# A change to a kernel

A Trainium2 kernel in raw Bass. Each change is traced through the code before it is run; then its result is given, and at the end why.

## The inputs

The reference program's inputs, by name, type and shape:

~~~text
x: float32 [16, 128, 128]
ctx_1024: float32 [16, 77, 128]
fside_BxSxS2_0: float32 [16, 128, 77]
mask_BxSxS2_ik1: int32 [16, 128, 77]
mask_BxS2_bf0: bool [16, 77]
mask_BxS2_bk0: bool [16, 77]
g_xattn: float32 [4]
g_ffn: float32 [4]
L0_xattn_wq_k: float32 [128, 128]
L0_xattn_wq_b: float32 [128]
L0_xattn_wk_k: float32 [128, 128]
L0_xattn_wk_b: float32 [128]
L0_xattn_wv_k: float32 [128, 128]
L0_xattn_wv_b: float32 [128]
L0_xattn_wo_k: float32 [128, 128]
L0_xattn_wo_b: float32 [128]
L0_ffn_gate_w: float32 [8, 128]
L0_ffn_w1: float32 [8, 128, 128]
L0_ffn_w2: float32 [8, 128, 128]
L1_xattn_Wq: float32 [128, 128]
L1_xattn_bq: float32 [128]
L1_xattn_Wk: float32 [128, 128]
L1_xattn_bk: float32 [128]
L1_xattn_Wv: float32 [128, 128]
L1_xattn_bv: float32 [128]
L1_xattn_Wo: float32 [128, 128]
L1_xattn_bo: float32 [128]
L1_ffn_router_w: float32 [8, 128]
L1_ffn_router_b: float32 [8]
L1_ffn_w1: float32 [8, 128, 512]
L1_ffn_b1: float32 [8, 512]
L1_ffn_w2: float32 [8, 512, 128]
L1_ffn_b2: float32 [8, 128]
L1_ffn_gamma: float32 [128]
L1_ffn_beta: float32 [128]
L2_xattn_Wq: float32 [128, 1024]
L2_xattn_bq: float32 [1024]
L2_xattn_Wk: float32 [128, 1024]
L2_xattn_bk: float32 [1024]
L2_xattn_Wv: float32 [128, 1024]
L2_xattn_bv: float32 [1024]
L2_xattn_Wo: float32 [1024, 128]
L2_xattn_bo: float32 [128]
L2_ffn_w1: float32 [512, 128]
L2_ffn_b1: float32 [512]
L2_ffn_w2: float32 [128, 512]
L2_ffn_b2: float32 [128]
L3_xattn_ln_g: float32 [128]
L3_xattn_ln_b: float32 [128]
L3_xattn_Wq: float32 [128, 512]
L3_xattn_Wkv: float32 [128, 1024]
L3_xattn_Wo: float32 [512, 128]
L3_ffn_Wr: float32 [128, 8]
L3_ffn_W1: float32 [8, 128, 512]
L3_ffn_b1: float32 [8, 512]
L3_ffn_W2: float32 [8, 512, 128]
L3_ffn_b2: float32 [8, 128]
~~~

## The kernel

This version passes the check below. Parts that the changes do not touch are left out, as marked.

~~~python
from contextlib import ExitStack
import concourse.bass as bass
from concourse import mybir
F32 = mybir.dt.float32
BF16 = mybir.dt.bfloat16
F16 = mybir.dt.float16
FP8 = mybir.dt.float8e4
U8 = mybir.dt.uint8
I32 = mybir.dt.int32
ALU = mybir.AluOpType
ACT = mybir.ActivationFunctionType
AXX = mybir.AxisListType.X
NB, S, D, K2 = 16, 128, 128, 77
EPS = 1e-5
NEG1 = -1.0e30
NEG3 = -3.3e38
CAP = 256
THR = 0.9
C_L0BQ, C_L0BK, C_L1BQ, C_L1BK, C_L1FB1, C_L2BQ, C_L2BK, C_L2FB1, C_L3FB1, C_LNG, C_LNB = (
    0, 1, 2, 3, 4, 8, 16, 24, 28, 60, 61)
NCOLS = 62
R_L2FB2, R_L0BV, R_L0BO, R_L1BV, R_L1BO, R_L1FB2, R_L2BV, R_L2BO, R_L3FB2 = (
    128 * i for i in (0, 1, 2, 3, 4, 5, 6, 14, 15))
NROWS = 128 * 23
KF_ID, KF_HM, KF_VM, KF_TRI, KF_IOTA, KF_MH = 0, 128, 144, 152, 216, 224
NKF = 228
KB_ID, KB_NEG, KB_ONE, KB_SEL, KB_M8, KB_T8 = 0, 128, 512, 640, 1256, 1384
NKB = 1512
INS = [
    ("kf", (128, NKF), F32), ("kb", (128, NKB), BF16), ("cols", (128, NCOLS), F32), ("rows", (92, 32), F32),
    ("gates", (128, 8), F32), ("gb", (128, 256), F32), ("mrow", (1, 2 * NB * K2), U8),
    ("x", (128, NB, D), F32), ("ctxT", (128, NB * K2), F32), ("fside", (128, NB, K2), F32),
    ("mask", (128, NB, K2), I32), ("w0", (128, 4, 128), F32), ("w1", (128, 4, 128), F32),
# ... lines 34 to 37 left out
    ("w3q", (128, 512), F32), ("w3kv", (128, 1024), F32), ("w3o", (128, 4, 128), F32),
    ("b2e", (8, 128), F32), ("wr3", (128, 8), F32), ("f3w1", (128, 8, 512), F32), ("f3w2", (128, 8, 4, 128), F32),
]
class Item:
    def __init__(self, name, stages, deps=()):
        self.name, self.stages, self.deps = name, stages, deps
def build(nc, I, out):
    ctx = ExitStack()
    with ctx:
        def sb(name, shape, dt=F32):
            return ctx.enter_context(nc.sbuf_tensor(name, shape, dt))
        def sem(name):
            return ctx.enter_context(nc.semaphore(name))
        queues = {q: [] for q in ("pe", "act", "dve", "pool", "sp")}
        done_sem = {q: sem(f"s_{q}") for q in ("pe", "act", "dve", "pool")}
        count = {q: 0 for q in queues}
        seen = {q: {} for q in queues}
        def wait(q, *tokens):
            for t in tokens:
                if t is None:
                    continue
                if isinstance(t, list):
                    wait(q, *t)
                    continue
                s, v = t
                if seen[q].get(id(s), 0) < v:
                    seen[q][id(s)] = v
                    queues[q].append(lambda e, s=s, v=v: e.wait_ge(s, v))
        def op(q, fn, *tokens):
            wait(q, *tokens)
            count[q] += 1
            queues[q].append(lambda e: fn(e).then_inc(done_sem[q], 1))
            return (done_sem[q], count[q])
        def quiet(q, fn, *tokens):
            wait(q, *tokens)
            queues[q].append(fn)
        def dma(dst, src, name, *tokens):
            wait("sp", *tokens)
            s = sem(name)
            queues["sp"].append(lambda e: e.dma_start(dst, src).then_inc(s, 16))
            return (s, 16)
        kf = sb("kf_s", [128, NKF])
        kb = sb("kb_s", [128, NKB], BF16)
        cols = sb("cols_s", [128, NCOLS])
        l0bqs = sb("l0bqs", [128, 1])
        rows = sb("rows_s", [92, 32])
        rtmp = sb("rtmp", [92, 2, 32])
        r16 = sb("r16", [4, 32], F16)
        rsplit = sb("rsplit", [92, 3, 32], BF16)
        rows3 = sb("rows3", [3, NROWS], BF16)
        gates = sb("gates_s", [128, 8])
        gt = sb("gt", [128, 8])
        gb = sb("gb_s", [128, 2, 128])
        gbs = sb("gbs", [128, 2, 128])
        mrow = sb("mrow_s", [1, 2, NB * K2], BF16)
        X = sb("X", [128, NB, D])
        ctxT = sb("ctxT_s", [128, NB * K2 + 4])
        R1 = sb("R1", [128, 4096])
        fside = R1[:, 0:1232].rearrange("p (b k) -> p b k", b=NB)
        maski = R1[:, 1232:2464].bitcast(I32).rearrange("p (b k) -> p b k", b=NB)
        nm = R1[:, 2464:3080].bitcast(BF16).rearrange("p (b k) -> p b k", b=NB)
        f3w1 = R1[:, :].rearrange("p (e f) -> p e f", e=8)
        R2 = sb("R2", [128, 4096])
        f0w1 = R2[:, 0:1024].rearrange("p (e f) -> p e f", e=8)
        f0w2 = R2[:, 1024:2048].rearrange("p (e f) -> p e f", e=8)
        w0 = R2[:, 2048:2560].rearrange("p (a n) -> p a n", a=4)
        w1 = R2[:, 2560:3072].rearrange("p (a n) -> p a n", a=4)
        f1w1 = R2[:, 3072:3584]
        f1w2 = R2[:, 3584:4096].rearrange("p (a n) -> p a n", a=4)
        f3w2 = R2[:, :].rearrange("p (e a n) -> p e a n", e=8, a=4)
        w2 = sb("w2_s", [128, 3, 1024])
        w2o = sb("w2o_s", [128, 8, 128])
        f2w1 = sb("f2w1_s", [128, 512])
        f2w2 = sb("f2w2_s", [128, 4, 128])
        f2w2q = sb("f2w2q", [128, 4, 128], FP8)
        w3q = sb("w3q_s", [128, 512])
        w3kv = sb("w3kv_s", [128, 1024])
        w3o = sb("w3o_s", [128, 4, 128])
        gate0 = sb("gate0_s", [128, 8])
        wr3 = sb("wr3_s", [128, 8])
        qT = sb("qT", [128, 2, 8, 256])
        kT = sb("kT", [128, 2464])
        KD = [v.rearrange("p (j b a k) -> p j b a k", j=8, b=2, a=2) for v in (kT[:, :], R1[:, 0:2464])]
        V = sb("V", [128, 2, 2, 1024])
        KM = kT[:, :].rearrange("p (s h k) -> p s h k", s=2, h=16)
        VB = V[:, :, :, :].rearrange("p s b n -> p (s b n)")[:, 0:2880].rearrange(
            "p (s a c n) -> p s a c n", s=4, a=2, c=5)
        NXN = 6
        xn = sb("xn", [128, NXN, 2, 128])
        xnT = sb("xnT", [128, 4, 512])
        st = sb("st", [128, NB, 6])
        mv = sb("mv", [128, NB, 2])
        vv = sb("vv", [128, NB, 2])
        rs = sb("rs", [128, NB])
        NP = 3
        P = sb("P", [128, NP, 640])
        mx = sb("mx", [128, 4, 8])
        kk = sb("kk", [128, 2, K2])
        sm = sb("sm", [128, 8, 8])
        rec = sb("rec", [128, 8, 8])
        PT = sb("PT", [128, 2, 8, 128])
        O = sb("O", [128, 3, 512])
        oT = sb("oT", [128, 4, 4, 128])
        hT = sb("hT", [128, 2, 4, 512])
        mrow8 = hT[0:1, 0, 0:2, :].rearrange("p a n -> p (a n)")[:, 0:616].bitcast(U8).rearrange(
            "p (a n) -> p a n", a=2)
        h8 = sb("h8", [128, 2, 4, 512], FP8)
        o16 = sb("o16", [128, 2, 4, 128], F16)
        lg = sb("lg", [128, NB, 8])
        pr = sb("pr", [128, NB, 8])
        rt = sb("rt", [128, 2, 4, 8])
        h8f = h8[:, :, :, :].rearrange("p i a n -> p (i a n)").bitcast(F32)
        bef = h8f[:, 0:256].rearrange("p (t i j) -> p t i j", t=4, i=8)
        beq = h8f[:, 256:512].rearrange("p (t i j) -> p t i j", t=4, i=8)
        ksel = sb("ksel", [128, NB, 8])
        RR = sb("RR", [128, NB, 8])
        RT = h8f[:, 512:640]
        cmpo = h8f[:, 640:1024].rearrange("p (a n) -> p a n", a=3)
        lo = sb("lo", [128, 1])
        thr = sb("thr", [128, 3])
        cf = sb("cf", [128, 3])
        cb = sb("cb", [128, 3], BF16)
        md = sb("md", [128, 1])
        q0 = sb("q0", [128, 4])
        SP = ctx.enter_context(nc.psum_tensor("SP", [128, 4, 512], F32))
        BK = ctx.enter_context(nc.psum_tensor("BK", [128, 4, 512], F32))
        ident = kf[:, KF_ID:KF_ID + 128]
        identb = kb[:, KB_ID:KB_ID + 128]
        oneb = kb[:, KB_ONE:KB_ONE + 128]
        bank_free = [None] * 4
        turn = [0]
        def bank():
            i = turn[0] % 4
            turn[0] += 1
            t = bank_free[i]
            bank_free[i] = "taken"
            assert t != "taken"
            return i, t
        L = {}
        dst = {"kf": kf[:], "kb": kb[:], "cols": cols[:], "rows": rows[:], "gates": gates[:],
               "gb": gb[:].rearrange("p a n -> p (a n)"),
               "mrow": mrow8.rearrange("p a n -> p (a n)"), "ctxT": ctxT[:, 0:NB * K2], "fside": fside, "mask": maski,
               "w0": w0, "w1": w1, "gate0": gate0[:], "f0w1": f0w1, "f0w2": f0w2, "f1w1": f1w1, "f1w2": f1w2,
# ... lines 181 to 187 left out
        for n in ("gates", "mask", "fside"):
            L[n] = dma(dst[n], I[n], "d_" + n)
        b2e = sb("b2e", [8, 128])
        dst["b2e"] = b2e[:]
        REST = ("b2e", "mrow", "gate0", "gb", "f0w1", "f0w2", "w1", "f1w1", "f1w2", "w2", "w2o", "f2w1", "f2w2", "w3q",
                "w3kv", "w3o", "wr3")
        for n in REST:
            L[n] = (sem("d_" + n), 16)
        def load_rest():
            for n in REST:
                queues["sp"].append(lambda e, n=n: e.dma_start(dst[n], I[n]).then_inc(L[n][0], 16))
        def xload(t):
            return L["x0"] if t < 2 else L["x1"]
# ... lines 201 to 205 left out
        T = {}
        def prep_rows():
# ... lines 208 to 214 left out
            for k in range(3):
                T_rows.append(dma(rows3[k:k + 1, 0:NROWS].rearrange("a (p n) -> a p n", n=32),
                                  rsplit[:, k, :], f"d_rows{k}", t))
            T["gt"] = op("act", lambda e: e.activation(gt[:], gates[:], ACT.Tanh), L["gates"])
            T["nm"] = op("pool", lambda e: e.tensor_scalar(nm, maski, -1.0, 1.0, ALU.mult, ALU.add), L["mask"])
        def prep_mrow():
            op("pool", lambda e: e.tensor_scalar(mrow[:, 0, :], mrow8[:, 0, :], NEG1, None, ALU.mult), L["mrow"])
            T["mrow"] = op("pool", lambda e: e.tensor_scalar(mrow[:, 1, :], mrow8[:, 1, :], -NEG3, NEG3, ALU.mult, ALU.add))
            hT_free[0] = (T["mrow"],)
        def prep_vm():
            for i in range(4):
                T["vm"] = op("pool", lambda e, i=i: e.tensor_copy(
                    VB[:, i, :, :, 64:72],
                    kf[:, KF_VM:KF_VM + 8].unsqueeze(1).unsqueeze(1).broadcast_to([128, 2, 5, 8])), L["kf"])
        def prep_f():
            T["gbs"] = op("pool", lambda e: e.tensor_scalar(gbs[:], gb[:], gt[:, 5:6], None, ALU.mult), T["gt"], L["gb"])
            T["f2q"] = op("pool", lambda e: e.tensor_copy(f2w2q[:], f2w2[:], saturate=False), L["f2w2"])
        XT = {}
# ... lines 233 to 252 left out
            def apply():
                for i, t in enumerate(tiles):
                    tt = op("dve", lambda e, i=i, t=t: e.tensor_scalar(
                        dsts[i], src[i], mv[:, t, 0:1], rs[:, t:t + 1], ALU.subtract, ALU.mult), tp, *free)
                return tt
# ... lines 258 to 260 left out
        def xn_slots(n):
            starts = [(xn_turn[0] + k) % NXN for k in range(NXN)]
            a = next(a for a in starts if a + n <= NXN and "taken" not in xn_free[a:a + n])
            xn_turn[0] = a + n
            fr = xn_free[a:a + n]
            for i in range(a, a + n):
                xn_free[i] = "taken"
            return a, fr
        xt_turn = [0]
        xt_free = [None] * 4
        def xt_slot():
            i = next(i for i in range(xt_turn[0], xt_turn[0] + 4) if xt_free[i % 4] != "taken") % 4
            xt_turn[0] = i + 1
            t = xt_free[i]
            xt_free[i] = "taken"
            return i, t
        def to_T(src, n, tok, affine=False, dst=None):
# ... lines 278 to 284 left out
            if dst is not None:
                te = op("act", lambda e: e.copy(dst, BK[:, bk, 0:128 * n]), tp)
                bank_free[bk] = te
                return None, te, tp
            s, sfr = xt_slot()
            if affine:
                te = op("act", lambda e: e.activation(xnT[:, s, 0:128 * n], BK[:, bk, 0:128 * n], ACT.Identity,
                                                      bias=cols[:, C_LNB:C_LNB + 1], scale=cols[:, C_LNG:C_LNG + 1]),
                        tp, sfr, L["cols"])
            else:
                te = op("act", lambda e: e.copy(xnT[:, s, 0:128 * n], BK[:, bk, 0:128 * n]), tp, sfr)
            bank_free[bk] = te
            return s, te, tp
        def mms(out_ap, pairs, first, *tokens, last_quiet=False, start=True):
            n = len(pairs)
            for i, (a, b) in enumerate(pairs):
                f = (lambda e, a=a, b=b, i=i: e.matmul(out_ap, a, b, start=(start and i == 0), stop=(i == n - 1),
                                                       skip_group_check=True))
                if i < n - 1 or last_quiet:
                    quiet("pe", f, *tokens)
                else:
                    t = op("pe", f, *tokens)
            return None if last_quiet else t
        CFG = [
# ... lines 309 to 317 left out
        def head_at(c, bk2, j):
            return bk2 * 4 + j
        def nop():
            pass
        def prep_item(c, p):
            l, H, dh, nblk = c["l"], c["H"], c["dh"], c["nblk"]
            HD = H * dh
# ... lines 325 to 335 left out
            def s0():
                a, fr = xn_slots(1)
                w["xn"] = a
                w["t"] = ln([X[:, t, :] for t in (t0, t1)], [xn[:, a, i, :] for i in range(2)], [t0, t1],
                            [(XT[c["step"], t],) for t in (t0, t1)], double=(l == 3), free=fr)
            def s0b():
                w["t"] = w["t"]()
            def s1():
                a = w["xn"]
                w["s"], w["t"], tp = to_T([xn[:, a, i, :] for i in range(2)], 2, w["t"], affine=(l == 3))
                xn_free[a] = tp
            def s2():
# ... lines 348 to 350 left out
                for j0 in range(0, nblk, 2):
                    nj = min(2, nblk - j0)
                    bk, bf = bank()
                    for j in range(j0, j0 + nj):
                        tq = mms(BK[:, bk, 256 * (j - j0):256 * (j - j0) + 256],
                                 [(Wq[:, 128 * j:128 * j + 128], xnT[:, s, 0:256])], True, w["t"], bf, *lw)
                    for j in range(j0, j0 + nj):
                        src = BK[:, bk, 256 * (j - j0):256 * (j - j0) + 256]
                        d = qT[:, sl, j, :]
                        if l == 0:
                            te = op("act", lambda e, d=d, src=src: e.activation(
                                d, src, ACT.Identity, bias=l0bqs[:, 0:1], scale=8 ** -0.5), tq, T_bqs, *fr)
                        elif cq is None:
                            te = op("act", lambda e, d=d, src=src: e.copy(d, src), tq, *fr)
                        else:
                            te = op("act", lambda e, d=d, src=src, j=j: e.activation(
                                d, src, ACT.Identity, bias=cols[:, cq + j:cq + j + 1]), tq, L["cols"], *fr)
                    bank_free[bk] = te
                xt_free[s] = tq
                w["tq"] = te
                for j0 in range(0, nblk if l > 1 else 0, 3):
                    nj = min(3, nblk - j0)
                    bk, bf = bank()
                    for j in range(j0, j0 + nj):
                        tk = mms(BK[:, bk, 154 * (j - j0):154 * (j - j0) + 154],
                                 [(Wk[:, 128 * j:128 * j + 128], ctxT[:, 154 * p:154 * p + 154])], True,
                                 bf, L["ctxT"], *lw)
                    kd, jb = KD[sl if l == 2 else 0], 0 if l == 2 else 4 * sl
                    te = []
                    for a in range(2):
                        eng = "dve" if a == 0 else "act"
                        for j in range(j0, j0 + (nj if ck is not None else 1)):
                            m = 1 if ck is not None else nj
# ... lines 384 to 386 left out
                            if ck is None:
                                f = (lambda e, d=d, src=src: e.tensor_copy(d, src)) if a == 0 else (
                                    lambda e, d=d, src=src: e.copy(d, src))
                            else:
                                bias = cols[64 * a:64 * a + 64, ck + j:ck + j + 1]
# ... lines 392 to 396 left out
                        te.append(t)
                    bank_free[bk] = te
                if l < 2:
                    te = [te]
                c.setdefault("tqk", {})[p] = (w["tq"], *te)
            def kz():
                s1()
                if l == 2 and p < 2:
                    for a in range(2):
                        w["kz"] = op("dve", lambda e, a=a: e.memset(
                            KD[sl][64 * a:64 * a + 64, :, :, 1 - a, :], 0.0), XT[1, 15], T["nm"], *slot_k.get(sl, ()))
            def s5():
                fr = slot_v.get(sl, ())
                slot_v[sl] = []
                tz = None
                if l == 2 and p < 2:
                    tz = op("dve", lambda e: e.memset(V[64:128, sl, :, :], 0.0), *fr)
                for b in range(2):
                    for n0 in range(0, HD, 512):
# ... lines 416 to 418 left out
                        if c["bv"] is not None:
                            pairs.append((kb[0:3, KB_ONE:KB_ONE + K2],
                                          rows3[:, c["bv"] + n0:c["bv"] + n0 + n]))
                        tv = mms(BK[0:K2, bk, 0:n], pairs, True, bf, L["ctxT"], L["kb"], *lw, *T_rows)
                        te = op("act", lambda e, b=b, n0=n0, n=n, bk=bk: e.copy(
                            V[0:K2, sl, b, n0:n0 + n], BK[0:K2, bk, 0:n]), tv, tz, *fr)
                        bank_free[bk] = te
                c.setdefault("tv", {})[p] = te
            return Item(("P", l, p), [s0, nop, s0b, kz, s2] + ([nop, s5] if l > 1 else []),
                        ([("F", l - 1, p // 2)] if l else []) + ([(-1, "A", 1, 15, 1)] if l == 2 else []))
        km_free, vb_free, c8_free = {}, {}, {}
        def kv_item(c, b):
# ... lines 431 to 434 left out
            def s0():
                bk, bf = bank()
                t = mms(BK[:, bk, 0:K2], [(wk, ctxT[:, K2 * b:K2 * b + K2])], True, bf, L["ctxT"], lw)
                te = op("act", lambda e: e.activation(kk[:, b % 2, :], BK[:, bk, 0:K2], ACT.Identity,
                                                      bias=cols[:, ck:ck + 1]), t, L["cols"],
                        *km_free.get(b % 2, ()))
                bank_free[bk] = te
                te = op("pool", lambda e: e.tensor_tensor(
                    KM[:, b % 2, :, :], kk[:, b % 2, :].unsqueeze(1).broadcast_to([128, 16, K2]),
                    kf[:, KF_HM:KF_HM + 16].unsqueeze(2).broadcast_to([128, 16, K2]), ALU.mult), te, L["kf"])
                c.setdefault("tkm", {})[b] = te
                km_free[b % 2] = []
            def s1():
                for u, (k0, k1) in enumerate(((0, 48), (48, 80))):
                    tc = op("act", lambda e, u=u, k0=k0, k1=k1: e.copy(
                        oT[:, 2 * (b % 2) + u, 1:1 + (k1 - k0) // 16, :].rearrange("p c n -> p (c n)").rearrange(
                            "p (k h) -> p k h", h=8),
                        ctxT[:, K2 * b + k0:K2 * b + k1].unsqueeze(2).broadcast_to([128, k1 - k0, 8])),
                        L["ctxT"], T_cz, c8_free.get(b % 2))
                for c0, nc_ in ((0, 4), (4, 1)):
# ... lines 455 to 465 left out
                    for a in range(2):
                        te = op("dve", lambda e, a=a, bk=bk, c0=c0, nc_=nc_: e.tensor_tensor(
# ... lines 468 to 470 left out
                            ALU.mult), t, L["kf"], *vb_free.get(b % 4, ()))
                    bank_free[bk] = te
                vb_free[b % 4] = []
                c.setdefault("tvb", {})[b] = te
# ... lines 475 to 483 left out
        def att_item(c, b, half, nhalf):
# ... lines 485 to 545 left out
            def a12():
                a1()
                a2()
            def a4():
                if l == 0:
                    pv = P[:, pi, 0:616].rearrange("p (k h) -> p h k", h=8)
                    for h in range(8):
                        w["te"] = op("act", lambda e, h=h: e.activation(
                            pv[:, h, :], SP[:, 2 * sbk + h // 4, K2 * (h % 4):K2 * (h % 4) + K2], ACT.Exp,
                            bias=mx[:, mi, h:h + 1]), w["t"], *w["fr"])
                    S_free[sbk] = w["te"]
                    return
                w["te"] = op("act", lambda e: e.activation(
                    P[:, pi, 0:616], P[:, pi, 0:616], ACT.Exp, scale=c["scale"]), w["t"])
# ... lines 560 to 611 left out
            def a7():
# ... lines 613 to 615 left out
                if dh == 8:
                    nn = 64 if l == 0 else 72
                    t = mms(BK[:, bk, 0:nn], [(PT[:, ti, i, :], VB[:, b % 4, half, i, 0:nn]) for i in range(5)],
                            True, w["te0"], bf, c["tvb"][b], T.get("vm") if l == 1 else None)
                    vb_free[b % 4].append(t)
# ... lines 621 to 625 left out
                te = op("dve", lambda e: e.tensor_tensor(
# ... lines 627 to 629 left out
                    *O_free.get(oi, ()))
                bank_free[bk] = te
                w["to"] = te
            def a7w():
# ... lines 634 to 636 left out
                for a in range(2):
# ... lines 638 to 644 left out
                    o, src = oT[r, ui, :, :].rearrange("p a n -> p (a n)"), BK[r, bk, :]
                    te.append(op("act", lambda e, o=o, src=src: e.copy(o, src), t, *oT_free.get(ui, ())) if a == 0
                              else op("dve", lambda e, o=o, src=src: e.tensor_copy(o, src), t,
                                      *oT_free.get(ui, ())))
                    bank_free[bk] = te[-1]
                PT_free[ti] = (t,)
                slot_v[sl].append(t)
                w["u"] = [(oT[:, ui, j, :], tuple(te), ui) for j in range(4)]
                if nhalf == 2 and half == 0:
                    c.setdefault("held", {})[b] = w["u"]
            def a8():
# ... lines 656 to 658 left out
                t = op("pe", lambda e, bk=bk: e.transpose(BK[0:64, bk, 0:128], O[:, oi, 0:64], ident),
                       w["to"], bf)
                te = op("act", lambda e: e.copy(oT[0:64, ui, 0, :], BK[0:64, bk, 0:128]), t,
                        *oT_free.get(ui, ()))
                w["u"] = [(oT[0:64, ui, 0, :], (te,), ui)]
                if half == 0:
                    c.setdefault("held", {})[b] = w["u"]
                bank_free[bk] = te
                O_free[oi] = (t,)
            def a9():
                if nhalf == 2 and half == 0:
                    return
                us = (c["held"].pop(b) if nhalf == 2 else []) + w["u"]
# ... lines 672 to 676 left out
                else:
                    wsb = w0h if l == 0 else w1h
                    lw = (T_w0h,) if l == 0 else (T_w1h,)
                    pairs = [(u[0], wsb[:, i, :]) for i, u in enumerate(us)]
                if c["bo"] is not None:
                    pairs.append((kb[0:3, KB_ONE:KB_ONE + 128], rows3[:, c["bo"]:c["bo"] + 128]))
                t = mms(BK[:, bk, 0:128], pairs, True, *[t for u in us for t in u[1]], bf, *lw, L["kb"], *T_rows)
                for u in us:
                    oT_free[u[2]] = (t,)
                te = op("dve", lambda e: e.scalar_tensor_tensor(
                    X[:, b, :], BK[:, bk, 0:128], gt[:, c["gate"]:c["gate"] + 1], X[:, b, :], ALU.mult, ALU.add),
                    t, T["gt"], XT[c["step"], b])
                bank_free[bk] = te
                XT[c["step"] + 1, b] = te
            return Item(("A", l, b, half), [a12, a4, a5, a6] + ([a7, a8, a9] if dh == 8 else [a7w, a9]), [(PREP_LEAD, "P", l, p)] + ([(2, "KV", l, b)] if l < 2 else []))
        w0h = sb("w0h", [64, 2, 128])
        w1h = sb("w1h", [64, 2, 128])
        T_w0h = dma(w0h[:], I["w0"][:, 3, :].rearrange("(a p) n -> p a n", a=2), "d_w0h")
        T_w1h = dma(w1h[:], I["w1"][:, 3, :].rearrange("(a p) n -> p a n", a=2), "d_w1h")
        hT_free = {}
        hT_n = [0]
        def h_slot():
            i = hT_n[0] % 2
            hT_n[0] += 1
            fr = hT_free.get(i, ())
            assert fr != "taken"
            hT_free[i] = "taken"
            return i, fr
        def ffn_head(w, step, g, dst=None):
            tiles = list(range(4 * g, 4 * g + 4))
            def s0():
                a, fr = xn_slots(2)
                w["xn"] = a
                w["v"] = [xn[:, a + i // 2, i % 2, :] for i in range(4)]
                w["t"] = ln([X[:, t, :] for t in tiles], w["v"], tiles, [(XT[step, t],) for t in tiles], free=fr)
            def s0b():
                w["t"] = w["t"]()
            def s1():
                w["s"], w["t"], w["tp"] = to_T(w["v"], 4, w["t"], dst=dst)
            return [s0, nop, s0b], s1, tiles
        gatein = {}
        def route_item(g):
# ... lines 719 to 722 left out
            def s2():
                xn_free[w["xn"]] = xn_free[w["xn"] + 1] = w["tp"]
                bk, bf = bank()
                for i in range(4):
                    t = mms(BK[:, bk, 8 * i:8 * i + 8], [(keep[:, 128 * i:128 * i + 128], gate0[:])], True,
                            w["t"], bf, L["gate0"])
                te = op("dve", lambda e: e.tensor_copy(lg[:, a:b, :].rearrange("p t e -> p (t e)"),
                                                       BK[:, bk, 0:32]), t)
                bank_free[bk] = te
                gatein[g] = (keep, w["t"])
                t = op("dve", lambda e: e.tensor_reduce(rt[:, 0, :, 0], lg[:, a:b, :], AXX, ALU.max), te)
                t = op("dve", lambda e: e.tensor_tensor(
                    lg[:, a:b, :], lg[:, a:b, :], rt[:, 0, :, 0:1].broadcast_to([128, 4, 8]), ALU.subtract), t)
                w["t"] = op("act", lambda e: e.activation(pr[:, a:b, :], lg[:, a:b, :], ACT.Exp), t)
            def s3():
                t = op("dve", lambda e: e.tensor_reduce(rt[:, 0, :, 1], pr[:, a:b, :], AXX, ALU.add), w["t"])
# ... lines 739 to 751 left out
            def s3b():
                bf_ = bef[:].rearrange("p t i j -> p t (i j)")
                bq_ = beq[:].rearrange("p t i j -> p t (i j)")
                tri = kf[:, KF_TRI:KF_TRI + 64].unsqueeze(1).broadcast_to([128, 4, 64])
                t = op("dve", lambda e: e.tensor_tensor(bq_, bq_, tri, ALU.mult), w["t1"])
                t = op("dve", lambda e: e.tensor_tensor(bf_, bf_, bq_, ALU.add), t)
                t = op("dve", lambda e: e.tensor_reduce(rt[:, 0, :, :], bef[:], AXX, ALU.add), t)
                w["rank"] = t
            def s3c():
                pj = pr[:, a:b, :].unsqueeze(2).broadcast_to([128, 4, 8, 8])
                t = w["rank"]
                for i in range(4):
                    t2 = op("dve", lambda e, i=i: e.tensor_tensor(bef[:, i], bef[:, i], pj[:, i], ALU.mult), t)
                t2 = op("dve", lambda e: e.tensor_reduce(rt[:, 1, :, :], bef[:], AXX, ALU.add), t2)
                t2 = op("dve", lambda e: e.tensor_scalar(ksel[:, a:b, :], rt[:, 1, :, :], THR, None, ALU.is_lt), t2)
                w["sel"] = t2
            def s3d():
                t, t2 = w["rank"], w["sel"]
                t = op("dve", lambda e: e.tensor_scalar(rt[:, 0, :, :], rt[:, 0, :, :], 1.0, None, ALU.add), t)
                t = op("dve", lambda e: e.tensor_tensor(RR[:, a:b, :], pr[:, a:b, :], rt[:, 0, :, :],
                                                        ALU.subtract), t)
                t = op("dve", lambda e: e.tensor_tensor(RR[:, a:b, :], RR[:, a:b, :], ksel[:, a:b, :],
                                                        ALU.mult), t, t2)
                t = op("dve", lambda e: e.tensor_scalar(rt[:, 1, :, :], ksel[:, a:b, :], -1.0, 1e9, ALU.add,
                                                        ALU.mult), t)
                w["t"] = op("dve", lambda e: e.tensor_tensor(RR[:, a:b, :], RR[:, a:b, :], rt[:, 1, :, :],
                                                             ALU.add), t)
                gatein["R", g] = w["t"]
            return Item(("R", g), [*s0, s1, s2, s3, s3b, s3c, s3d], [("A", 0, 4 * g + i, 1) for i in range(4)])
        def search_item():
            def s0():
# ... lines 783 to 786 left out
                t = op("dve", lambda e: e.memset(lo[:], -8.0))
                bank_free[bk] = tR
                cnt3 = SP[:, 0, 0:3]
                sfree = S_free[0]
                fill = moe_fill(0)
                j3 = kf[:, KF_IOTA + 5:KF_IOTA + 8]
                step = 4.0
                for it in range(14):
                    t = op("dve", lambda e, step=step: e.scalar_tensor_tensor(
                        thr[:], j3, step, lo[:, 0:1].broadcast_to([128, 3]), ALU.mult, ALU.add), t)
# ... lines 797 to 829 left out
                t = op("dve", lambda e: e.scalar_tensor_tensor(
                    ksel[:].rearrange("p t e -> p (t e)"), BK[:, bk, 0:128], gt[:, 4:5],
                    pr[:].rearrange("p t e -> p (t e)"), ALU.mult, ALU.mult), tm, T["gt"])
                bank_free[bk] = t
                gatein["S"] = t
            return Item(("S",), [s0], [("R", g) for g in range(4)])
        q0b = sb("q0b", [128, 2], BF16)
        moe_w = {}
        def moe_fill(g):
            return moe0_item(g, True)
        def moe0_item(g, parts_only=False):
            w = moe_w.setdefault(g, {})
            tiles = list(range(4 * g, 4 * g + 4))
            def parts(h):
# ... lines 844 to 846 left out
                for k in range(4):
                    e_ = 4 * h + k
                    bk, bf = bank()
                    t = mms(BK[:, bk, :], [(f0w1[:, e_, :], xs)], True, xt, bf, L["f0w1"])
                    te = op("act", lambda e, k=k, bk=bk: e.activation(hT[:, i, k, :], BK[:, bk, :], ACT.Gelu),
                            t, *fr)
                    bank_free[bk] = te
                    w["t", h] = te
                    if h == 1 and k == 3:
                        slot_k.setdefault(g % 2, []).append(t)
                    yield
            def up(h):
                def s():
                    for _ in parts(h):
                        pass
                return s
            def fill():
                yield from parts(0)
                yield from parts(1)
            def down(h):
                def s():
                    i = w["h", h]
                    for k in range(4):
                        e_ = 4 * h + k
                        bk, bf = bank()
                        for j in range(4):
                            t = mms(BK[:, bk, 128 * j:128 * j + 128],
                                    [(hT[:, i, k, 128 * j:128 * j + 128], f0w2[:, e_, :])], True,
                                    w["t", h], bf, L["f0w2"])
                        for j in range(4):
# ... lines 877 to 881 left out
                            XT[2, tl] = te
                        bank_free[bk] = te
                    hT_free[i] = (t,)
                return s
# ... lines 886 to 892 left out
        def f1_item(g):
            w = {}
            s0, s1, tiles = ffn_head(w, 3, g)
            def s2():
                i, fr = h_slot()
                w["h"] = i
                for k in range(4):
                    bk, bf = bank()
                    t = mms(BK[:, bk, :], [(f1w1[:, 128 * k:128 * k + 128], xnT[:, w["s"], :])], True, w["t"], bf,
                            L["f1w1"])
                    te = op("act", lambda e, k=k, bk=bk: e.activation(
                        hT[:, i, k, :], BK[:, bk, :], ACT.Relu, bias=cols[:, C_L1FB1 + k:C_L1FB1 + k + 1]), t, *fr)
                    bank_free[bk] = te
                xt_free[w["s"]] = t
                w["t"] = te
            def s3():
# ... lines 909 to 911 left out
                for j in range(4):
                    t = mms(BK[:, bk, 128 * j:128 * j + 128],
                            [(hT[:, i, k, 128 * j:128 * j + 128], f1w2[:, k, :]) for k in range(4)]
                            + [(kb[0:3, KB_ONE:KB_ONE + 128], rows3[:, R_L1FB2:R_L1FB2 + 128])], True,
# ... lines 916 to 918 left out
                te = op("dve", lambda e: e.tensor_tensor(z, BK[:, bk, :], z, ALU.add), t, w["tp"])
                bank_free[bk] = te
                w["t"] = te
            def s4():
                w["t"] = ln(w["v"], w["v"], tiles, [(w["t"],)] * 4)
            def s4b():
                w["t"] = w["t"]()
            def s5():
                a = w["xn"]
                z = xn[:, a:a + 2, :, :].rearrange("p a b n -> p (a b) n")
                t = op("pool", lambda e: e.tensor_tensor(
                    z, z, gbs[:, 0:1, :].broadcast_to([128, 4, 128]), ALU.mult), w["t"], T["gbs"])
                t = op("pool", lambda e: e.tensor_tensor(
                    z, z, gbs[:, 1:2, :].broadcast_to([128, 4, 128]), ALU.add), t)
                xs = X[:, 4 * g:4 * g + 4, :]
                t = op("dve", lambda e: e.tensor_tensor(xs, z, xs, ALU.add), t)
                xn_free[a] = xn_free[a + 1] = t
                for tl in tiles:
                    XT[4, tl] = t
            return Item(("F", 1, g), [*s0, s1, s2, s3, s4, nop, s4b, s5], [("A", 1, 4 * g + i, 1) for i in range(4)])
        h8_free = {}
        def f2_item(g):
            w = {}
            s0, s1, tiles = ffn_head(w, 5, g)
            def s2():
                xn_free[w["xn"]] = xn_free[w["xn"] + 1] = w["tp"]
                i = g % 2
                for k in range(4):
                    bk, bf = bank()
                    t = mms(BK[:, bk, :], [(f2w1[:, 128 * k:128 * k + 128], xnT[:, w["s"], :])], True, w["t"], bf,
                            L["f2w1"])
                    te = op("act", lambda e, k=k, bk=bk: e.activation(
                        h8[:, i, k, :], BK[:, bk, :], ACT.Relu, bias=cols[:, C_L2FB1 + k:C_L2FB1 + k + 1],
                        saturate=False), t, *h8_free.get(i, (gatein["S"],)))
                    bank_free[bk] = te
                xt_free[w["s"]] = t
                w["t"] = te
            def s3():
                i = g % 2
                bk, bf = bank()
                for j in range(4):
                    t = mms(BK[:, bk, 128 * j:128 * j + 128],
                            [(h8[:, i, k, 128 * j:128 * j + 128], f2w2q[:, k, :]) for k in range(4)]
                            + [(kb[0:3, KB_ONE:KB_ONE + 128], rows3[:, R_L2FB2:R_L2FB2 + 128])], True,
                            w["t"], bf, T["f2q"], *T_rows)
                h8_free[i] = (t,)
                te = op("act", lambda e: e.copy(o16[:, i, :, :].rearrange("p a n -> p (a n)"), BK[:, bk, :]), t,
                        XT.get((6, 4 * (g - 2))))
                bank_free[bk] = te
                xs = X[:, 4 * g:4 * g + 4, :]
                t = op("dve", lambda e: e.scalar_tensor_tensor(xs, o16[:, i, :, :], gt[:, 6:7], xs, ALU.mult,
                                                               ALU.add), te)
                for tl in tiles:
                    XT[6, tl] = t
            return Item(("F", 2, g), [*s0, s1, s2, s3], [("A", 2, 4 * g + i, 1) for i in range(4)])
        wsel = sb("wsel", [128, NB, 8])
        t8 = sb("t8", [128, NB, 4])
        wT = sb("wT", [8, 512])
        wT_free = []
        def f3_item(g):
            w = {}
            s0, s1, tiles = ffn_head(w, 7, g)
            a, b = 4 * g, 4 * g + 4
            def s2():
                xn_free[w["xn"]] = xn_free[w["xn"] + 1] = w["tp"]
                bk, bf = bank()
                for i in range(4):
                    t = mms(BK[:, bk, 8 * i:8 * i + 8], [(xnT[:, w["s"], 128 * i:128 * i + 128], wr3[:])], True,
                            w["t"], bf, L["wr3"])
                te = op("dve", lambda e: e.tensor_copy(lg[:, a:b, :].rearrange("p t e -> p (t e)"),
                                                       BK[:, bk, 0:32]), t)
                bank_free[bk] = te
                w["r"] = te
            def s3():
                bc = lambda ap: ap.broadcast_to([128, 4, 8])
                t = op("dve", lambda e: e.tensor_reduce(t8[:, a:b, 0], lg[:, a:b, :], AXX, ALU.max), w["r"])
                t = op("dve", lambda e: e.tensor_tensor(lg[:, a:b, :], lg[:, a:b, :], bc(t8[:, a:b, 0:1]),
                                                        ALU.subtract), t)
                tx = op("act", lambda e: e.activation(pr[:, a:b, :], lg[:, a:b, :], ACT.Exp), t)
                t = op("dve", lambda e: e.tensor_scalar(wsel[:, a:b, :], lg[:, a:b, :], 0.0, None, ALU.is_ge), t)
                t = op("dve", lambda e: e.tensor_tensor(
                    wsel[:, a:b, :], wsel[:, a:b, :],
                    kf[:, KF_IOTA:KF_IOTA + 8].unsqueeze(1).broadcast_to([128, 4, 8]), ALU.mult), t)
                t = op("dve", lambda e: e.tensor_reduce(t8[:, a:b, 1], wsel[:, a:b, :], AXX, ALU.max), t)
                t = op("dve", lambda e: e.tensor_tensor(wsel[:, a:b, :], wsel[:, a:b, :], bc(t8[:, a:b, 1:2]),
                                                        ALU.is_equal), t)
                t = op("dve", lambda e: e.tensor_reduce(t8[:, a:b, 2], pr[:, a:b, :], AXX, ALU.add), tx, t)
                t = op("dve", lambda e: e.reciprocal(t8[:, a:b, 3], t8[:, a:b, 2]), t)
                t = op("dve", lambda e: e.tensor_scalar(t8[:, a:b, 3], t8[:, a:b, 3], gt[:, 7:8], None,
                                                        ALU.mult), t)
                w["w"] = op("dve", lambda e: e.tensor_tensor(wsel[:, a:b, :], wsel[:, a:b, :],
                                                             bc(t8[:, a:b, 3:4]), ALU.mult), t)
            def s4():
                bk, bf = bank()
                for i in range(4):
                    t = op("pe", lambda e, i=i: e.transpose(BK[0:8, bk, 128 * i:128 * i + 128],
                                                            wsel[:, a + i, :], ident), w["w"], bf)
                w["wt"] = bank_free[bk] = op("act", lambda e: e.copy(wT[:], BK[0:8, bk, :]), t, *wT_free)
            def s4b():
                bk, bf = bank()
                for i in range(4):
                    t = mms(BK[:, bk, 128 * i:128 * i + 128], [(wT[:, 128 * i:128 * i + 128], b2e[:])], True,
                            w["wt"], bf, L["b2e"])
                wT_free[:] = [t]
                xs = X[:, a:b, :].rearrange("p t n -> p (t n)")
                te = op("dve", lambda e: e.tensor_tensor(xs, xs, BK[:, bk, :], ALU.add), t,
                        *[XT.get((8, tl), XT[7, tl]) for tl in tiles])
                bank_free[bk] = te
                for tl in tiles:
                    XT[8, tl] = te
            def up(e_):
                def s():
                    i, fr = h_slot()
                    w["h", e_] = i
                    for k in range(4):
                        bk, bf = bank()
                        t = mms(BK[:, bk, :], [(f3w1[:, e_, 128 * k:128 * k + 128], xnT[:, w["s"], :])], True,
                                w["t"], bf, L["f3w1"])
                        te = op("act", lambda e, k=k, bk=bk: e.activation(
                            hT[:, i, k, :], BK[:, bk, :], ACT.Gelu,
                            bias=cols[:, C_L3FB1 + 4 * e_ + k:C_L3FB1 + 4 * e_ + k + 1]), t, *fr)
                        bank_free[bk] = te
                    w["t", e_] = te
                    if e_ == 7:
                        xt_free[w["s"]] = t
                return s
            def down(e_):
                def s():
                    i = w["h", e_]
                    bk, bf = bank()
                    for j in range(4):
                        t = mms(BK[:, bk, 128 * j:128 * j + 128],
                                [(hT[:, i, k, 128 * j:128 * j + 128], f3w2[:, e_, k, :]) for k in range(4)], True,
                                w["t", e_], bf, L["f3w2"])
                    for j in range(4):
                        tl = tiles[j]
                        prev = XT.get((8, tl), XT[7, tl])
                        te = op("dve", lambda e, j=j, tl=tl: e.scalar_tensor_tensor(
                            X[:, tl, :], BK[:, bk, 128 * j:128 * j + 128], wsel[:, tl, e_:e_ + 1], X[:, tl, :],
                            ALU.mult, ALU.add), t, w["w"], prev)
                        XT[8, tl] = te
                    bank_free[bk] = te
                    hT_free[i] = (t,)
                return s
            sts = [*s0, s1, s2, s3]
            seq = [up(0)]
            for e_ in range(1, 8):
# ... lines 1066 to 1069 left out
            def run(x):
                for f in x if isinstance(x, tuple) else (x,):
                    if isinstance(f, tuple):
                        run(f)
                    else:
                        f()
            sts += [lambda x=x: run(x) for x in seq]
            def store():
                T_out.append(dma(out[:, 4 * g:4 * g + 4, :], X[:, 4 * g:4 * g + 4, :], f"d_out{g}", XT[8, 4 * g + 3]))
            sts.append(store)
            return Item(("F", 3, g), sts, [("A", 3, 4 * g + i, 0) for i in range(4)] + ([(8, "F", 3, g - 1)] if g else []))
        T_out = []
        def load3a():
            L["f3w1"] = dma(f3w1, I["f3w1"], "d_f3w1", XT[5, 15])
        def load3b():
            L["f3w2"] = dma(f3w2, I["f3w2"], "d_f3w2", XT[4, 15])
        A_SEQ = [(l, b, h) for l in range(4) for b in range(NB) for h in range(2 if l < 3 else 1)]
        place = {k: i for i, k in enumerate(A_SEQ)}
        beside = {0: []}
        PREP_LEAD = 5
        for l in range(4):
            for p in range(8):
                beside.setdefault(max(0, place[l, 2 * p, 0] - PREP_LEAD), []).append(prep_item(CFG[l], p))
            if l == 0:
                beside[0].append(Item(("rows",), [prep_rows, load_rest]))
            if l < 2:
                for b in range(NB):
                    beside.setdefault(max(0, place[l, b, 0] - 2), []).append(kv_item(CFG[l], b))
        ffn = {0: route_item, 1: f1_item, 2: f2_item, 3: f3_item}
        for l in range(4):
            for g in range(4):
                i = place[l, 4 * g + 3, 1 if l < 3 else 0] + 5
                if l == 0:
                    i = min(i, place[1, 0, 0])
                beside.setdefault(min(i, len(A_SEQ)), []).append(ffn[l](g))
        i = place[1, 0, 0]
        beside.setdefault(i, []).extend([search_item()]
                                        + [moe0_item(g) for g in range(4)])
        beside.setdefault(place[3, 0, 0], []).append(Item(("load3a",), [load3a], [("A", 2, 15, 1)]))
        beside.setdefault(place[2, 8, 0], []).append(
            Item(("load3b",), [load3b], [("F", 1, g) for g in range(4)]))
        for k, (i, f) in enumerate(((18, prep_mrow), (21, prep_vm), (25, prep_f))):
            beside.setdefault(i, []).append(Item(("late", k), [f]))
        start, plan = {}, {}
        def ready(it, t):
            return all((d[1:] in start and start[d[1:]][0] + d[0] <= t) if isinstance(d[0], int) else
                       (d in start and start[d][0] + start[d][1] <= t) for d in it.deps)
        def add(it, t):
            start[it.name] = (t, len(it.stages))
            for k, s in enumerate(it.stages):
                rank = (0 if k == 1 else 1) if it.name[0] == "A" else 2
                plan.setdefault(t + k, []).append((rank, s))
        pending = [(i, it) for i in sorted(beside) for it in beside[i]]
        att = [att_item(CFG[l], b, h, 2 if l < 3 else 1) for l, b, h in A_SEQ]
        t = i = 0
        while pending or i < len(att):
            for k, it in list(pending):
                if k <= i and ready(it, t):
                    add(it, t)
                    pending.remove((k, it))
            if i < len(att) and ready(att[i], t):
                add(att[i], t)
                i += 1
            t += 1
            assert t < 2000, (i, [it.name for _, it in pending])
        for t in sorted(plan):
            for _, s in sorted(plan[t], key=lambda x: x[0]):
                s()
        for t in T_out:
            wait("sp", t)
        block = ctx.enter_context(nc.Block())
        for name, q in (("sync", "sp"), ("gpsimd", "pool"), ("scalar", "act"), ("vector", "dve"), ("tensor", "pe")):
            def body(eng, q=q):
                for f in queues[q]:
                    f(eng)
            {"sync": block.sync, "gpsimd": block.gpsimd, "scalar": block.scalar, "vector": block.vector,
             "tensor": block.tensor}[name](body)
def kernel(**a):
    import numpy as np
    import ml_dtypes
    import concourse.bacc as bacc
    from concourse.bass_utils import run_bass_kernel_spmd
    f = {k: np.asarray(v) for k, v in a.items()}
    cc = np.ascontiguousarray
    bf = ml_dtypes.bfloat16
    p = np.arange(128)
    kf = np.zeros((128, NKF), np.float32)
    kf[:, KF_ID:KF_ID + 128] = np.eye(128)
    kf[:, KF_HM:KF_HM + 16] = p[:, None] // 8 == np.arange(16)[None]
    kf[:, KF_VM:KF_VM + 8] = p[:, None] % 8 == np.arange(8)[None]
    kf[:, KF_TRI:KF_TRI + 64] = (np.arange(8)[None, :] < np.arange(8)[:, None]).reshape(-1)
    kf[:, KF_IOTA:KF_IOTA + 8] = 8 - np.arange(8)
    kf[:, KF_MH:KF_MH + 4] = -0.5
    kb = np.zeros((128, NKB), np.float32)
    kb[:, KB_ID:KB_ID + 128] = np.eye(128)
    r = np.float32(-1e9)
# ... lines 1166 to 1175 left out
    m = {
# ... lines 1177 to 1184 left out
        "gates": np.broadcast_to(np.concatenate([f["g_xattn"], f["g_ffn"]])[None], (128, 8)),
        "gb": np.broadcast_to(np.concatenate([f["L1_ffn_gamma"], f["L1_ffn_beta"]])[None], (128, 256)),
        "mrow": np.stack([f["mask_BxS2_bf0"], f["mask_BxS2_bk0"]]).reshape(1, -1),
        "x": f["x"].transpose(1, 0, 2),
# ... lines 1189 to 1201 left out
        "w3o": f["L3_xattn_Wo"].reshape(4, 128, 128).transpose(1, 0, 2),
        "b2e": f["L3_ffn_b2"], "wr3": f["L3_ffn_Wr"], "f3w1": f["L3_ffn_W1"].transpose(1, 0, 2),
        "f3w2": f["L3_ffn_W2"].reshape(8, 4, 128, 128).transpose(2, 0, 1, 3),
    }
    nc = bacc.Bacc("TRN2", target_bir_lowering=False, num_devices=1)
    aps, arrays = {}, {}
    for name, shape, dt in INS:
# ... lines 1209 to 1211 left out
        aps[name] = nc.dram_tensor("in_" + name, list(shape), dt, kind="ExternalInput").ap()
    out = nc.dram_tensor("out_x", [NB, 128, 128], F32, kind="ExternalOutput").ap()
# ... lines 1214 to 1217 left out
~~~

## The check

Each version is built for the chip and then run in the instruction-level simulator with its race detector on. The run must end, and the outputs must be finite and agree with the reference within bounds. A version can fail by a data race, a semaphore race, a deadlock, NaN or inf, wrong values, a read of memory that it has not written, or a refusal by the build. The simulator fills memory that was never written with NaN and refuses most reads of bytes that still belong to an earlier tile.

## Change 1, to the kernel above

~~~diff
--- before.py
+++ after.py
@@ -88,7 +88,7 @@
         gates = sb("gates_s", [128, 8])
         gt = sb("gt", [128, 8])
         gb = sb("gb_s", [128, 2, 128])
-        gbs = sb("gbs", [128, 2, 128])
+        gbs = gb
         mrow = sb("mrow_s", [1, 2, NB * K2], BF16)
         X = sb("X", [128, NB, D])
         ctxT = sb("ctxT_s", [128, NB * K2 + 4])
@@ -129,7 +129,7 @@
         mv = sb("mv", [128, NB, 2])
         vv = sb("vv", [128, NB, 2])
         rs = sb("rs", [128, NB])
-        NP = 3
+        NP = 4
         P = sb("P", [128, NP, 640])
         mx = sb("mx", [128, 4, 8])
         kk = sb("kk", [128, 2, K2])
@@ -973,7 +973,7 @@
             return Item(("F", 2, g), [*s0, s1, s2, s3], [("A", 2, 4 * g + i, 1) for i in range(4)])
         wsel = sb("wsel", [128, NB, 8])
         t8 = sb("t8", [128, NB, 4])
-        wT = sb("wT", [8, 512])
+        wTh = [v[0:8, :, :].rearrange("p a n -> p (a n)") for v in (w0h, w1h)]
         wT_free = []
         def f3_item(g):
             w = {}
@@ -1013,11 +1013,13 @@
                 for i in range(4):
                     t = op("pe", lambda e, i=i: e.transpose(BK[0:8, bk, 128 * i:128 * i + 128],
                                                             wsel[:, a + i, :], ident), w["w"], bf)
-                w["wt"] = bank_free[bk] = op("act", lambda e: e.copy(wT[:], BK[0:8, bk, :]), t, *wT_free)
+                for v in range(2):
+                    w["wt"] = bank_free[bk] = op("act", lambda e, v=v: e.copy(
+                        wTh[v], BK[0:8, bk, 256 * v:256 * v + 256]), t, *wT_free)
             def s4b():
                 bk, bf = bank()
                 for i in range(4):
-                    t = mms(BK[:, bk, 128 * i:128 * i + 128], [(wT[:, 128 * i:128 * i + 128], b2e[:])], True,
+                    t = mms(BK[:, bk, 128 * i:128 * i + 128], [(wTh[i // 2][:, 128 * (i % 2):128 * (i % 2) + 128], b2e[:])], True,
                             w["wt"], bf, L["b2e"])
                 wT_free[:] = [t]
                 xs = X[:, a:b, :].rearrange("p t n -> p (t n)")
@@ -1117,7 +1119,7 @@
         def add(it, t):
             start[it.name] = (t, len(it.stages))
             for k, s in enumerate(it.stages):
-                rank = (0 if k == 1 else 1) if it.name[0] == "A" else 2
+                rank = (0 if k == 1 else 1.2 if k == 3 and it.name[1] < 2 else 1) if it.name[0] == "A" else 2
                 plan.setdefault(t + k, []).append((rank, s))
         pending = [(i, it) for i in sorted(beside) for it in beside[i]]
         att = [att_item(CFG[l], b, h, 2 if l < 3 else 1) for l, b, h in A_SEQ]
~~~

### Trace

1. The diff in order.
   - `gbs = gb`: the scaled gamma/beta buffer becomes the loaded buffer; 1024 B per partition go away.
   - `NP = 4`: `P` becomes [128, 4, 640] fp32, one more slot of 2560 B.
   - `wTh`: two [8, 256] views of `w0h` and `w1h` replace `wT` (2048 B).
   - f3 `s4`: one ACT copy of 512 columns becomes two copies of 256.
   - f3 `s4b`: the stationary operand comes from `wTh[i // 2]`.
   - `add`: stage 3 of attention items of layers 0 and 1 gets rank 1.2, so its emission order changes.

2. Space. Growth is 2560 B; 1024 + 2048 = 3072 B are released. The net is 512 B less per partition, since the [8, 512] tile reserved its bytes on all partitions. No space refusal can come from this.

3. Does the in-place scaling lose or double anything? The only printed reader of `gb` is `prep_f`: `tensor_scalar(gbs[:], gb[:], gt[:, 5:6], ...)` on pool, waiting on `T["gt"]` and `L["gb"]`. The DMA for "gb" is issued once, in `load_rest`, and its full 16 is awaited before the write. Input and output are the same [128, 2, 128] pattern, each element read before its own write. `prep_f` runs once, as one "late" item. Later readers are in f1 `s5`, with `T["gbs"]` in the waits. They expect the scaled values under the name `gbs`, with the same shape. Closed by that token.

4. Order of definition for `wTh`. `w0h = sb("w0h", [64, 2, 128])` and `w1h` stand after `att_item` and before `f3_item`, and `wTh` is built after both. `v[0:8, :, :]` merges 2 × 128 contiguous columns into 256. The start partition is 0, matching `b2e` [8, 128] and the `BK[0:8, ...]` source.

5. Can the ACT write into `w0h` overtake its DMA or its last matmul reads? Readers are in `a9`: `wsb = w0h if l == 0 else w1h`, only on the branch using `T_w0h` or `T_w1h`; the branch for l ≥ 2 is partly unseen, but `wsb` is chosen in the `else`. Those matmuls wait for the DMA tokens on the PE queue. The f3 copy waits for `t`, the token of the fourth transpose in the same `s4`. That transpose is emitted after the attention of layer 3, hence after every layer 0 and 1 `a9` on PE. The Trainium skill's TensorE page says MATMULs start and complete in program order, so the PE count in `t` covers those reads, and through them the DMA completion. Both writes are ordered.

6. Groups against each other. For g = 0 `wT_free` is empty, needing only step 5. After `s4b` of g = 0, `wT_free[:] = [t]` with t the fourth matmul, which covers readers of both halves. For g = 1, both copies carry `*wT_free`; the second wait is dropped by `seen`, which is sound because ACT already waited. Where `s4` and `s4b` sit in `seq` is left out, but the list and its order are unchanged.

7. Columns. v = 0 copies `BK[0:8, bk, 0:256]`, v = 1 copies 256:512. Matmul i = 0, 1 reads `wTh[0]` at 0 and 128; i = 2, 3 reads `wTh[1]` at 0 and 128. These are the old columns 0, 128, 256, 384. `v=v` fixes the loop variable, and `wTh[v]` indexes by integer.

8. Is one token enough for two copies? `w["wt"]` and `bank_free[bk]` hold the second copy's count. ACT is strict FIFO per the skill's TensorE page, and the semaphore value N needs all N increments, the first copy's among them. So neither the matmuls nor the next user of the bank start before both copies are complete.

9. The rank change. At a steady t, item i is at stage 0, i−1 at 1, i−2 at 2, i−3 at 3, i−4 at 4. Before, the order was a4(i−1), a9(i−6), a8(i−5), a7(i−4), a6(i−3), a5(i−2), a12(i). Now a6(i−3) follows a12(i), still ahead of rank 2. `it.name[1]` is the layer for "A" names, so `< 2` is well defined.

10. P slots. Suppose a12 or a later stage takes slot n % NP and a6 frees it (those lines are left out). With three slots, a12(i) would want the slot of i−3 before a6(i−3) has recorded its read, leaving a stale token. With four, i = 10 takes slot 2, last used by item 6, whose a6 was emitted at t−1. First trips: items 0 to 3 take fresh slots; item 4 starts at t = 4 or later, while a6(0) is emitted three ticks after item 0. Delays in starting items only widen this distance. The fourth slot is what the new order needs.

11. Columns 616:640 of slot 3: a7 contracts five chunks of 128, so the padding matters. Who initialises it is in left-out lines and cannot be checked; the same applies to the modulus and any constant tied to three slots.

12. PT slots. There are two. a6(i−3) writes the slot that a7(i−5) read, emitted at t−1, and a7(i−4) still precedes a6(i−3) in the tick. a7(i−3) comes a tick later, so `w["te0"]` exists. `O` is written in a7 and read in a8, both unmoved. `S_free` is set in a4 at rank 0 for layer 0 and is untouched.

13. `mx` has four slots: a12(i) reuses that of i−4, whose printed read as `bias=mx[...]` is in a4, three ticks back.

14. Deadlock or a bank assertion? Each token is created when its instruction is emitted, so reordering whole stages only gives waits on earlier emissions. Printed stages set `bank_free[bk]` before ending; a6's body is unseen. Every taker receives that bank's latest token.

15. Boundary between layers 1 and 2: every layer 1 a6 at 1.2 comes before the first layer 2 a12, so four P slots still hold. Layer 2 a6 returns to rank 1, after older a7w. PT order is kept: one item per stage per tick.

16. Weighing. No fault follows from printed lines. The riskiest new access is the f3 ACT write into `w0h`/`w1h`, closed by the transpose token `t` in `s4`. The residue is the unseen padding and slot code for P. The forecast is a pass.

Verdict before the run: it passes the check (chance of passing: 88 in 100).

### Result

The version passed the check.

## Why change 1 passed

A near version was refused by the build:

~~~text
AssertionError: ran out of SBUF while allocating tensor t8 (dt.float32[128, 16, 4]); need 256B, have 0B (base=229344, top=229344)
  line 1214, in kernel: build(nc, aps, out.rearrange("b s d -> s b d"))
  line 975, in build: t8 = sb("t8", [128, NB, 4])
  line 48, in sb: return ctx.enter_context(nc.sbuf_tensor(name, shape, dt))
~~~

From that version to this one:

~~~diff
--- before.py
+++ after.py
@@ -89,5 +89,5 @@
         gt = sb("gt", [128, 8])
         gb = sb("gb_s", [128, 2, 128])
-        gbs = sb("gbs", [128, 2, 128])
+        gbs = gb
         mrow = sb("mrow_s", [1, 2, NB * K2], BF16)
         X = sb("X", [128, NB, D])
@@ -974,5 +974,5 @@
         wsel = sb("wsel", [128, NB, 8])
         t8 = sb("t8", [128, NB, 4])
-        wT = sb("wT", [8, 512])
+        wTh = [v[0:8, :, :].rearrange("p a n -> p (a n)") for v in (w0h, w1h)]
         wT_free = []
         def f3_item(g):
@@ -1014,9 +1014,11 @@
                     t = op("pe", lambda e, i=i: e.transpose(BK[0:8, bk, 128 * i:128 * i + 128],
                                                             wsel[:, a + i, :], ident), w["w"], bf)
-                w["wt"] = bank_free[bk] = op("act", lambda e: e.copy(wT[:], BK[0:8, bk, :]), t, *wT_free)
+                for v in range(2):
+                    w["wt"] = bank_free[bk] = op("act", lambda e, v=v: e.copy(
+                        wTh[v], BK[0:8, bk, 256 * v:256 * v + 256]), t, *wT_free)
             def s4b():
                 bk, bf = bank()
                 for i in range(4):
-                    t = mms(BK[:, bk, 128 * i:128 * i + 128], [(wT[:, 128 * i:128 * i + 128], b2e[:])], True,
+                    t = mms(BK[:, bk, 128 * i:128 * i + 128], [(wTh[i // 2][:, 128 * (i % 2):128 * (i % 2) + 128], b2e[:])], True,
                             w["wt"], bf, L["b2e"])
                 wT_free[:] = [t]
~~~

The place where the version could most easily break is SBUF space. The near version already has the fourth `P` slot (640 × 4 = 2560 B per partition), but still allocates `gbs` (1024 B) and `wT` (2048 B). Its message puts `base` and `top` both at 229344 when `t8` needs 256 B. With `wT` still to come, it is 2304 B short.

`gbs = gb` and the `wTh` views of `w0h` and `w1h` release 3072 B. Allocation then ends at 229344 − 1024 + 256 = 228576, leaving 768 B. The rule, that all tensors must fit below `top`, comes from the message.

Both reuses stay ordered in code:
- `prep_f` scales `gb` in place once, after `L["gb"]`. The f1 readers wait on `T["gbs"]`.
- The ACT copies into `wTh` wait on `t`, the fourth transpose. PE issues it after every layer 0 and 1 `a9` matmul that reads `w0h` or `w1h`, and the Trainium skill's TensorE page says matmuls complete in program order.
- For later groups, that same newer PE count also covers the matmuls that read `wTh` for the previous group, provided `s4b` of that group was emitted before; the order in `seq` is left out.

On a chip. No chip run of this version is shown, and a pass in the simulator leaves that open.

The trace in hindsight. Step 2 decided it: 2560 − 3072 = −512 B, which matches the slack implied by the message, 256 B in the original kernel and 768 B now. Steps 3 and 5 closed the price of that space.

Step 5 is false where it says "emitted after the attention of layer 3". Group 0 depends on only the first four of the sixteen layer 3 items. The conclusion holds, since those follow all of layer 1.

Step 14 is too broad where it says each token is created when its instruction is emitted. The tokens of the `REST` loads are made before `load_rest` queues their DMAs. The rank change moves neither that item nor those DMAs.

Steps 10 and 11 rested on left-out slot and padding lines for `P`, step 14 on the unseen body of a6, and step 6 on the unseen order in `seq`. The pass settles these for the simulator. Whether three slots would fail under the new rank is not run.

To carry over. When a change pays for a larger buffer by aliasing others, add up the bytes against the build's limit. Then check that each reused buffer's old readers precede its new writer through a token that covers them.
